# A change to a kernel

A Trainium2 kernel in Tile for eight cores. Each change is traced through the code before it is run; then its result is given, and at the end why.

## The inputs

From the reference program:

~~~python
kernel_name = 'mk_xattn_ffn_d1_seqx_r2_0ffeea'
~~~

The reference program's inputs, by name, type and shape, before any split over the cores:

~~~text
x: bfloat16 [4, 1024, 512]
ctx_1024: bfloat16 [4, 1024, 512]
L0_xattn_Wq: bfloat16 [512, 512]
L0_xattn_Wk: bfloat16 [512, 512]
L0_xattn_Wv: bfloat16 [512, 512]
L0_xattn_bv: bfloat16 [512]
L0_xattn_Wo: bfloat16 [512, 512]
L0_xattn_bo: bfloat16 [512]
L0_ffn_controller: bfloat16 [512, 32, 4]
L0_ffn_f1: bfloat16 [512, 32, 4, 32]
L0_ffn_bias: bfloat16 [32, 4, 32]
L0_ffn_f2: bfloat16 [32, 4, 32, 512]
~~~

## The kernel

This version passes the check below. Parts that the changes do not touch are left out, as marked.

~~~python
from collections import deque
import numpy as np
import ml_dtypes
import concourse.bass as bass
from concourse import mybir
from concourse.kernels.custom_comms.operand import get_peer_info
from concourse.libnrt import PhysicalAddress
from concourse.replica_groups import logical_to_physical_core_id
FP32 = mybir.dt.float32
BF16 = mybir.dt.bfloat16
ACT = mybir.ActivationFunctionType
ALU = mybir.AluOpType
AX = mybir.AxisListType
ENG = mybir.EngineType
SCALE = float(1.0 / np.sqrt(32.0))
# ... lines 16 to 18 left out
GROUPS = [list(range(8))]
C_BM = 0
C_REP = C_BM + 128
C_GM = C_REP + 1024
C_IND = C_GM + 256
# ... lines 24 to 30 stand in the diff
        "x": (pair, None, None),
        "ctx_1024": (pair, None, None),
        "L0_xattn_Wk": ("hbm", None),
        "L0_xattn_Wv": ("hbm", None),
        "L0_xattn_bv": ("hbm",),
    }
def _const_table():
    c = np.zeros((128, C_END), np.float32)
# ... lines 39 to 44 stand in the diff
    c[:, C_GM:C_IND] = (p % 8) == (t // 32)
    cc = np.arange(512)[None]
    for b in range(2):
        c[:, C_IND + 512 * b : C_IND + 512 * (b + 1)] = p == 16 * b + cc // 32
    c[:, C_ONE:C_TIE] = 1.0
    c[0, C_TIE:C_BD] = np.tile(np.linspace(0.0, 1e-6, 32, dtype=np.float32), 4)
# ... lines 51 to 64 left out
        for T in range(4):
# ... lines 66 to 69 left out
def kernel(tc, ins, outs):
# ... lines 71 to 75 left out
    bounce = nc.dram_tensor("own_bounce", [128, 8, 512], BF16)
# ... lines 77 to 82 left out
    ):
        clock = {"t": 0.0, "mm": 0}
        def mm_tile(dt=FP32):
            clock["mm"] += 1
            return pp.tile([128, 512], dt, name="mm", tag="mm", bufs=3)
        ident = wp.tile([128, 128], BF16, name="ident")
        cst = wp.tile([128, C_END], BF16, name="cst")
        msk = wp.tile([128, 2, 2, 64], BF16, name="msk")
        x_sb = wp.tile([128, 4, 512], BF16, name="x_sb")
        every = [wp.tile([128, 8, 512], BF16, name="every%d" % u) for u in range(3)]
# ... lines 93 to 95 left out
        woT = wp.tile([128, 4, 512], BF16, name="woT")
# ... lines 97 to 101 left out
        bo = wp.tile([128, 512], BF16, name="bo")
        ctl = wp.tile([128, 4, 128], BF16, name="ctl")
        bia = wp.tile([128, 128], BF16, name="bia")
        hs = nc.scalar.partition_id() % 2
# ... lines 106 to 116 left out
        f1 = wp.tile([128, 4, 4096], BF16, name="f1")
        f2 = wp.tile([128, 32, 512], BF16, name="f2")
        f1v = ins["L0_ffn_f1"].rearrange("(k p) e s f -> p k (e s f)", p=128)
        f2v = ins["L0_ffn_f2"].rearrange("e s f d -> (s f) e d")
        eps_t = wp.tile([128, 1], FP32, name="eps_t")
        nc.vector.memset(eps_t[:], EPS)
        xn = wp.tile([128, 4, 512], BF16, name="xn", tag="D")
        xnT = wp.tile([128, 4, 512], BF16, name="xnT", tag="E")
        QT = wp.tile([128, 4, 512], BF16, name="QT")
        KTs = [wp.tile([128, 2, 2, 512], BF16, name="KT%d" % i) for i in range(2)]
# ... lines 127 to 133 stand in the diff
        yout = wp.tile([128, 4, 512], BF16, name="yout")
        state = {"evac": 0}
        def evac(out_ap, in_ap, eng=None):
            if eng is None:
                state["evac"] += 1
                eng = "v" if state["evac"] % 2 else "s"
            if eng == "v":
                nc.vector.tensor_copy(out=out_ap, in_=in_ap)
            else:
                nc.scalar.copy(out=out_ap, in_=in_ap)
        def transpose8(dst, c0, srcs, eng=None):
            n = len(srcs)
            clock["mm"] += 1
            ps = pp.tile([128, 1024], BF16, name="mm", tag="mm", bufs=3)
            for i, src in enumerate(srcs):
                for k in range(4):
                    nc.tensor.transpose(ps[:, 512 * i + 128 * k : 512 * i + 128 * k + 128], src[:, 128 * k : 128 * k + 128], ident[:])
            evac(
                dst[:, :, c0 : c0 + 128 * n].rearrange("p k (i c) -> p i k c", i=n),
                ps[:, 0 : 512 * n].rearrange("p (i k c) -> p i k c", i=n, k=4), eng,
            )
        def ln_stats(src, Ts):
            n = len(Ts)
            mv = kp.tile([128, n, 2], FP32, name="mv%d" % n)
            for i, T in enumerate(Ts):
                st = kp.tile([128, 6], FP32, name="st", bufs=4)
                nc.vector.bn_stats(out=st[:], in_=src[:, T])
                nc.vector.bn_aggr(out=mv[:, i], in_=st[:])
            rs = kp.tile([128, n], FP32, name="rs%d" % n)
# ... lines 163 to 173 left out
        def q_proj(m, half, eng="v"):
            ps = mm_tile()
            c = slice(256 * half, 256 * half + 256)
            for k in range(4):
                nc.tensor.matmul(ps[:, 0:256], lhsT=wqT[:, k, 128 * m : 128 * m + 128], rhs=xnT[:, k, c], start=k == 0, stop=k == 3)
            evac(QT[:, m, c], ps[:, 0:256], eng)
            yield 0.55, 0.0, False
        def k_proj(m, c, eng=None):
            ps = mm_tile()
            for k in range(4):
                nc.tensor.matmul(
                    ps[:], lhsT=wkT[:, k, 128 * m : 128 * m + 128], rhs=ctxT[:, k, 512 * c : 512 * c + 512],
                    start=k == 0, stop=k == 3,
                )
                if k == 1:
                    yield 0.55, 0.0, True
            evac(KTs[0][:, c, m], ps[:], eng)
            yield 0.55, 0.0, False
        def v_proj(t2):
            ps = mm_tile()
            for u in range(2):
                t = 2 * t2 + u
                for k in range(4):
                    nc.tensor.matmul(
                        ps[:, 256 * u : 256 * u + 256], lhsT=ctxT[:, k, 128 * t : 128 * t + 128], rhs=wvT[:, k],
                        start=k == 0 and u == 0, stop=k == 3, skip_group_check=True,
                    )
                if u == 0:
                    yield 0.6, 0.0, True
            nc.vector.tensor_tensor(
                out=Vs[0][:, 2 * t2 : 2 * t2 + 2, :, 0:32],
                in0=ps[:].rearrange("p (u a c) -> p u a c", u=2, a=8),
# ... lines 206 to 269 stand in the diff
            def step(self):
                before = clock["mm"]
                r = next(self.gen, None)
                if r is None:
                    self.done = True
                    self.hold = None
                    return
                clock["t"] = max(clock["t"], self.ready) + r[0]
                self.ready = clock["t"] + r[1]
                if not r[2]:
                    self.hold = None
                elif self.hold is None:
                    self.hold = before
        def settle(streams, n, but=None):
            for st in streams:
                while st is not but and st.hold is not None and clock["mm"] + n - st.hold > 3:
                    st.step()
# ... lines 287 to 292 left out
        def run_filler(streams, until, heat=False):
            while clock["t"] < until:
# ... lines 295 to 299 left out
                else:
                    if not heat:
                        return
                    heater(min([until] + [st.ready for st in streams if not st.done and st.ready > clock["t"]]), streams)
        def attention(units, dues, streams, after, tail):
            pend = deque()
            pv = {}
# ... lines 307 to 350 stand in the diff
            ends = kp.tile([128, 4], FP32, name="ends", bufs=1)
            flat = recs[:].rearrange("p h m b a -> p (h m b a)")
            nc.vector.tensor_reduce(out=ends[:, 0:1], in_=flat, axis=AX.X, op=ALU.min)
            nc.vector.tensor_reduce(out=ends[:, 1:2], in_=flat, axis=AX.X, op=ALU.max)
# ... lines 355 to 360 left out
            with tc.collective(replica_groups=GROUPS, shared_outs=[flags[:]], sems=1) as cc:
                cc.remote_dma_broadcast_einops(flags[:], good[:], remote_sem=cc.sems[0], repeat="R p f -> S p R f")
                cc.wait_inc(cc.sems[0], 16, acquire=[flags[:]])
        def rows_in_range():
# ... lines 365 to 368 left out
            count = kp.tile([128, 1], mybir.dt.int32, name="count", bufs=1)
            nc.vector.tensor_copy(out=count[:], in_=ps[:, 0:1])
            return count
        def attention_with_max():
            with tc.For_i(0, 4, 1) as T:
# ... lines 374 to 380 stand in the diff
                    for a in range(4):
                        rr = 32 * a
                        ps = pp.tile([128, 1024], FP32, name="s", tag="s", bufs=2)
                        for c in range(2):
# ... lines 385 to 403 left out
                        po = pp.tile([128, 32], FP32, name="pv", tag="pv", bufs=1)
                        for k in range(8):
                            nc.tensor.matmul(
                                po[:], lhsT=prT[:, 128 * k : 128 * k + 128], rhs=Vs[m // 2][:, k, 4 * (m % 2) + a, 0:32],
                                start=k == 0, stop=k == 7,
                            )
                        nc.vector.tensor_scalar(out=at[:, rr : rr + 32], in0=po[:], scalar1=col[:, 3:4], scalar2=None, op0=ALU.mult)
# ... lines 411 to 602 stand in the diff
        def pair_exchange(part):
            K = [t[:, part] for t in KTs]
            V = [t[:, 4 * part : 4 * part + 4] for t in Vs]
            with tc.collective(replica_groups=GROUPS, shared_outs=[K[1], V[1]], sems=2, alternate_barrier_sems=True) as cc:
                for arm in tc.SwitchCoreId([ENG.Pool], n=256):
                    to = route(arm, arm.logical % 8 ^ 1)
                    kw = dict(pid=to.peer_pid, routing_id=to.peer_routing_id, dma_engine_mask=to.peer_dma_mask)
                    cc.remote_dma(K[1], K[0], remote_sem=cc.sems[0], **kw)
                    cc.remote_dma(V[1], V[0], remote_sem=cc.sems[1], **kw)
                for k in (2 * part, 2 * part + 1):
                    nc.gpsimd.memset(f1[0:1, k, 0:1], 0.0)
                    nc.sync.dma_start(out=f1[:, k], in_=f1v[:, k])
                for k in range(4 * part):
                    nc.gpsimd.memset(f2[0:1, 8 * k, 0:1], 0.0)
                    nc.sync.dma_start(out=f2[:, 8 * k : 8 * k + 8], in_=f2v[:, 8 * k : 8 * k + 8])
# ... lines 618 to 642 stand in the diff
                        for r in range(1, 8):
# ... lines 644 to 655 stand in the diff
            hp = nc.gpsimd.partition_id() % 2
            nc.gpsimd.dma_start(out=x_sb[96:128], in_=xv[3, bass.ds(hp, 1)].rearrange("o r T d -> (o r) T d"))
            nc.gpsimd.dma_start(out=ident[:], in_=eye[:, :])
            nc.gpsimd.dma_start(out=bo[:], in_=ins["L0_xattn_bo"][:].unsqueeze(0).broadcast_to([128, 512]))
# ... lines 660 to 667 left out
                nc.tensor.matmul(ps[:], lhsT=warm[:, 0:128], rhs=warm, start=True, stop=True)
            def xn_t(T, eng=None):
                transpose8(xnT, 128 * T, [xn[:, T], xn[:, T + 1]], eng)
            def ln(T):
# ... lines 672 to 679 stand in the diff
            def now(gen):
                for _ in gen:
                    pass
            def piece(cost, f, *a):
                f(*a)
                yield cost, 0.0, False
# ... lines 686 to 691 left out
            dues = deque()
            for due, gen in (
                (1, piece(0.0, pair_exchange, 0)),
                (2, q_proj(1, 0, "v")),
                (4, q_proj(2, 0, "v")),
                (5, piece(0.0, ln, 2)),
# ... lines 698 to 749 stand in the diff
~~~

## The check

Each version is built for the chip and then run in the instruction-level simulator with its race detector on. The run must end, and the outputs must be finite and agree with the reference within bounds. A version can fail by a data race, a semaphore race, a deadlock, NaN or inf, wrong values, a read of memory that it has not written, or a refusal by the build. The simulator fills memory that was never written with NaN and refuses most reads of bytes that still belong to an earlier tile. Tile gives a tile its slot at its first write; tiles of one tag take their slots in the order in which the code first writes them, while other ready work may be reordered; a deadlock over slots is found when the kernel is built. The race detector takes semaphore waits and drains, with what follows from them, as order. Queue order serves between TensorE's matmuls and transposes, except in the row-tile case below; on another engine it does not order a compute instruction's write after an earlier compute instruction's read, whatever the distance. It also counts as data races, when nothing orders them, two engines on one PSUM bank and 32-partition quadrant, reads included; two matmuls from different row tiles of one tiling mode into one bank and quadrant; and two Pool instructions in which different Q7 cores both read or both write the same 16 partitions, the cores being counted from each operand's start partition. A wait on an engine's compute instruction covers its earlier compute instructions. Most reads of SBUF or PSUM bytes last written under another tensor's name are refused, padding included.

## Change 1, to the kernel above

~~~diff
--- before.py
+++ after.py
@@ -24,7 +24,8 @@
 C_ONE = C_IND + 1024
 C_TIE = C_ONE + 128
 C_BD = C_TIE + 128
-C_END = C_BD
+C_HM = C_BD
+C_END = C_HM + 256
 def input_shard_spec():
     pair = ("core_a", "core_b")
     return {
@@ -39,6 +40,8 @@
     p = np.arange(128)[:, None]
     r = np.arange(128)[None]
     c[:, C_BM:C_REP] = (p // 32) == (r % 32) // 8
+    for u in range(2):
+        c[:, C_HM + 128 * u : C_HM + 128 * u + 128] = c[:, C_BM:C_REP] * (r % 8 // 4 == u)
     for q in range(8):
         c[:, C_REP + 128 * q : C_REP + 128 * (q + 1)] = p == 16 * q + 4 * (r // 32) + (r % 32) // 8
     t = np.arange(256)[None]
@@ -127,7 +130,6 @@
         Vs = [wp.tile([128, 8, 8, 33], BF16, name="V%d" % i) for i in range(2)]
         attnT = wp.tile([128, 4, 512], BF16, name="attnT")
         x1 = wp.tile([128, 4, 512], FP32, name="x1")
-        xb = wp.tile([128, 2, 512], FP32, name="xb")
         recs = wp.tile([128, 2, 4, 2, 4], FP32, name="recs")
         x2 = wp.tile([128, 4, 512], BF16, name="x2", tag="D")
         x2T = wp.tile([128, 4, 512], BF16, name="x2T", tag="E")
@@ -206,64 +208,74 @@
                 in1=bv[:].rearrange("p (a c) -> p a c", a=8).unsqueeze(1).broadcast_to([128, 2, 8, 32]), op=ALU.add,
             )
             yield 0.6, 0.0, False
-        def unit_qk(m, half, tp):
-            base = 256 * half
-            off = max(0, 128 * tp - base)
+        def columns(T, tp):
+            return (0 if T else 128 * tp), (128 if T else 256)
+        def key_blocks(T, tp):
+            if not T:
+                return [2 * tp, 2 * tp + 1], 0
+            if not tp:
+                return [0, 1, 2, 3], None
+            return ([4, 5], 0) if T == 2 else ([4, 5, 6, 7], 2)
+        def unit_qk(m, T, tp):
+            lo, hi = columns(T, tp)
             KT = KTs[m // 2]
-            s = [pp.tile([128, 2, 2, 256], FP32, name="s", tag="s", bufs=2) for _ in range(2)]
-            for u in range(2):
+            s = [pp.tile([128, 2, 512 // hi, hi], FP32, name="s", tag="s", bufs=2) for _ in range(2)]
+            for j, t in enumerate(key_blocks(T, tp)[0]):
                 for hd in range(4):
                     r = 32 * hd
-                    t = 2 * tp + u
                     nc.tensor.matmul(
-                        s[hd // 2][:, hd % 2, u, off:256],
+                        s[hd // 2][:, hd % 2, j, lo:hi],
                         lhsT=KT[r : r + 32, t // 4, m % 2, 128 * (t % 4) : 128 * (t % 4) + 128],
-                        rhs=QT[r : r + 32, m, base + off : base + 256],
+                        rhs=QT[r : r + 32, m, 128 * T + lo : 128 * T + hi],
                         start=True, stop=True, tile_position=(r, 0),
                     )
             return s
-        def unit_exp(m, half, tp, hp, s, pt):
-            off = max(0, 128 * tp - 256 * half)
+        def unit_exp(m, T, tp, hp, s, pt):
+            lo, hi = columns(T, tp)
+            n = len(key_blocks(T, tp)[0])
             hs = slice(2 * hp, 2 * hp + 2)
-            nc.scalar.activation(out=pt[:, hs, :, off:256], in_=s[:, :, :, off:256], func=ACT.Exp, scale=SCALE)
-        def unit_mask(m, half, tp, pt):
-            off = 128 * tp - 256 * half
-            if off < 0:
+            nc.scalar.activation(out=pt[:, hs, 0:n, lo:hi], in_=s[:, :, 0:n, lo:hi], func=ACT.Exp, scale=SCALE)
+        def unit_mask(m, T, tp, pt):
+            j = key_blocks(T, tp)[1]
+            if j is None:
                 return
-            eng = nc.vector if (m, half, tp) == (3, 1, 3) else nc.gpsimd
-            eng.memset(pt[:, :, 1, off : off + 64], 0.0)
+            lo = columns(T, tp)[0]
+            eng = nc.vector if (m, T) == (3, 3) else nc.gpsimd
+            eng.memset(pt[:, :, j + 1, lo : lo + 64], 0.0)
             for u in range(2):
-                c = off + 64 * u
+                c = lo + 64 * u
                 eng.tensor_tensor(
-                    out=pt[:, :, u, c : c + 64], in0=pt[:, :, u, c : c + 64],
-                    in1=msk[:, 1 if tp == 0 else 0, u].unsqueeze(1).broadcast_to([128, 4, 64]), op=ALU.mult,
+                    out=pt[:, :, j + u, c : c + 64], in0=pt[:, :, j + u, c : c + 64],
+                    in1=msk[:, 1 if not T and not tp else 0, u].unsqueeze(1).broadcast_to([128, 4, 64]), op=ALU.mult,
                 )
-        def unit_pv(m, half, tp, pt, pv):
-            off = max(0, 128 * tp - 256 * half)
+        def unit_pv(m, T, tp, pt, pv):
             V = Vs[m // 2]
-            nt = 2 * half + 2
-            for u in range(2):
-                t = 2 * tp + u
-                for sb in range(off // 128, 2):
+            ts = key_blocks(T, tp)[0]
+            lo, hi = columns(T, tp)
+            for j, t in enumerate(ts):
+                for c in range(lo, hi, 128):
+                    sb = c // 128
                     for a in range(4):
                         nc.tensor.matmul(
-                            pv[:, sb, a], lhsT=pt[:, a, u, 128 * sb : 128 * sb + 128], rhs=V[:, t, 4 * (m % 2) + a, :],
-                            start=(t == 0 and sb == 0 and a == 0), stop=(u == 1 and tp == min(nt - 1, 2 * half + sb)), skip_group_check=True,
+                            pv[:, sb, a], lhsT=pt[:, a, j, c : c + 128], rhs=V[:, t, 4 * (m % 2) + a, :],
+                            start=(t == 0 and sb == 0 and a == 0), stop=t == 2 * (T + sb) + 1, skip_group_check=True,
                         )
-        def unit_norm(m, half, pv):
-            rec = recs[:, half, m]
-            nc.vector.reciprocal(out=rec, in_=pv[:, :, :, 32])
+        def unit_norm(m, T, pv):
+            n = 1 if T else 2
+            rec = recs[:, T // 2, m, T % 2 : T % 2 + n]
+            nc.vector.reciprocal(out=rec, in_=pv[:, 0:n, :, 32])
             at = kp.tile([128, 2, 128], BF16, name="at")
             nc.vector.tensor_tensor(
-                out=at[:].rearrange("p b (a c) -> p b a c", a=4), in0=pv[:, :, :, 0:32],
-                in1=rec.unsqueeze(3).broadcast_to([128, 2, 4, 32]), op=ALU.mult,
+                out=at[:, 0:n].rearrange("p b (a c) -> p b a c", a=4), in0=pv[:, 0:n, :, 0:32],
+                in1=rec.unsqueeze(3).broadcast_to([128, n, 4, 32]), op=ALU.mult,
             )
             return at
-        def unit_out(m, half, at):
+        def unit_out(m, T, at):
+            n = 1 if T else 2
             ps = mm_tile(BF16)
-            for sb in range(2):
+            for sb in range(n):
                 nc.tensor.transpose(ps[:, 128 * sb : 128 * sb + 128], at[:, sb], ident[:])
-            evac(attnT[:, m, 256 * half : 256 * half + 256], ps[:, 0:256], "v")
+            evac(attnT[:, m, 128 * T : 128 * (T + n)], ps[:, 0 : 128 * n], "v")
         class Stream:
             def __init__(self, gen):
                 self.gen, self.ready, self.hold, self.done = gen, 0.0, None, False
@@ -307,44 +319,45 @@
             late = deque()
             act = 0.0
             def flush():
-                m, half, tp, pt = pend.popleft()
+                m, T, tp, pt = pend.popleft()
                 if tp == 0:
-                    pv[m, half] = pp.tile([128, 2, 4, 33], FP32, name="pv", tag="pv", bufs=1)
-                unit_pv(m, half, tp, pt, pv[m, half])
+                    pv[m, T] = pp.tile([128, 2, 4, 33], FP32, name="pv", tag="pv", bufs=1)
+                unit_pv(m, T, tp, pt, pv[m, T])
                 clock["t"] += 0.3
-                if tp == 2 * half + 1:
-                    late.append((m, half, unit_norm(m, half, pv.pop((m, half)))))
-                    after(m, half)
-            for i, (m, half, tp) in enumerate(units):
+                if tp == 1:
+                    late.append((m, T, unit_norm(m, T, pv.pop((m, T)))))
+            def put(m, T, at):
+                settle(streams, 1)
+                unit_out(m, T, at)
+                clock["t"] += 0.2
+                after(m, T)
+            for i, (m, T, tp) in enumerate(units):
                 while dues and dues[0][0] <= i:
                     st = dues.popleft()[1]
+                    st.ready = min(st.ready, clock["t"])
                     while not st.done:
                         settle(streams, 1, st)
                         st.step()
-                pt = kp.tile([128, 4, 2, 256], BF16, name="pt", bufs=3)
-                s = unit_qk(m, half, tp)
+                pt = kp.tile([128, 4, 4, 128] if T else [128, 4, 2, 256], BF16, name="pt", bufs=3)
+                s = unit_qk(m, T, tp)
                 for hp in range(2):
-                    unit_exp(m, half, tp, hp, s[hp], pt)
-                unit_mask(m, half, tp, pt)
-                full = 128 * tp - 256 * half <= 0
+                    unit_exp(m, T, tp, hp, s[hp], pt)
+                unit_mask(m, T, tp, pt)
+                lo, hi = columns(T, tp)
                 clock["t"] = max(clock["t"], act) + 0.4
-                act = clock["t"] + (2.05 if full else 1.2)
+                act = clock["t"] + (2.05 if (hi - lo) * len(key_blocks(T, tp)[0]) == 512 else 1.2)
                 if late:
-                    settle(streams, 1)
-                    unit_out(*late.popleft())
-                    clock["t"] += 0.2
+                    put(*late.popleft())
                 if len(pend) > 1:
                     flush()
-                pend.append((m, half, tp, pt))
-                print(i, clock, act, len(dues))
+                pend.append((m, T, tp, pt))
                 run_filler([st for _, st in dues] + streams, act - 0.3, True)
             while pend or late:
                 out = late.popleft() if late else None
                 if pend:
                     flush()
                 if out:
-                    settle(streams, 1)
-                    unit_out(*out)
+                    put(*out)
                 run_filler(tail if pend or late else [], clock["t"] + 1.0)
         flags = wp.tile([128, 8, 16], BF16, name="flags")
         def share_range_check():
@@ -374,7 +387,7 @@
                 rows = bass.ds(T * 128, 128)
                 hide = kp.tile([128, 1024], BF16, name="hide", tag="inner", bufs=1)
                 nc.sync.dma_start(out=hide[:], in_=causal[bass.ds(h * 128, 128), bass.ds(T * 1024, 1024)])
-                qs = kp.tile([128, 4, 128], BF16, name="qs", tag="perm")
+                qs = kp.tile([128, 4, 128], BF16, name="qs", tag="perm", bufs=1)
                 nc.vector.tensor_copy(out=qs[:], in_=QT[:, :, rows])
                 for m in range(4):
                     at = kp.tile([128, 128], BF16, name="at")
@@ -411,192 +424,248 @@
                     ps = mm_tile(BF16)
                     nc.tensor.transpose(ps[:, 0:128], at[:], ident[:])
                     nc.vector.tensor_copy(out=attnT[:, m, rows], in_=ps[:, 0:128])
-        def ffn_steps(half):
-            T0, c0 = 2 * half, 256 * half
-            Ts = (T0, T0 + 1)
-            if half:
-                sums = [pp.tile([128, 2, 512], FP32, name="s", tag="s", bufs=2)[:, 0] for _ in Ts]
-                for T, ps in zip(Ts, sums):
-                    nc.tensor.matmul(ps, lhsT=ident[:], rhs=x_sb[:, T], start=True, stop=False)
-                    nc.tensor.matmul(ps, lhsT=cst[0:1, C_ONE : C_ONE + 128], rhs=bo[0:1], start=False, stop=False)
-                    for k in range(3):
-                        nc.tensor.matmul(ps, lhsT=attnT[:, k, 128 * T : 128 * T + 128], rhs=woT[:, k], start=False, stop=False)
-                    yield 1.3, (0.0 if T == T0 else 1e9), False
-                for T, ps in zip(Ts, sums):
-                    nc.tensor.matmul(ps, lhsT=attnT[:, 3, 128 * T : 128 * T + 128], rhs=woT[:, 3], start=False, stop=True)
-            for i, T in enumerate(Ts):
-                if half:
-                    src = sums[i]
-                else:
-                    ps = mm_tile()
-                    for k in range(4):
-                        nc.tensor.matmul(ps[:], lhsT=attnT[:, k, 128 * T : 128 * T + 128], rhs=woT[:, k], start=k == 0, stop=k == 3)
-                        if k == 1:
-                            yield 0.6, 0.0, True
-                    src = x1[:, T]
-                    nc.vector.tensor_tensor(out=src, in0=ps[:], in1=xb[:, T], op=ALU.add)
-                st = kp.tile([128, 6], FP32, name="st", bufs=4)
-                nc.vector.bn_stats(out=st[:], in_=src)
-                mv = kp.tile([128, 2], FP32, name="mv1")
-                nc.vector.bn_aggr(out=mv[:], in_=st[:])
-                rs = kp.tile([128, 1], FP32, name="rs1")
-                nc.scalar.activation(out=rs[:], in_=mv[:, 1:2], func=ACT.Ln, bias=eps_t[:])
-                nc.scalar.activation(out=rs[:], in_=rs[:], func=ACT.Exp, scale=-0.5)
-                nc.vector.tensor_scalar(
-                    out=x2[:, T], in0=src, scalar1=mv[:, 0:1], scalar2=rs[:], op0=ALU.subtract, op1=ALU.mult,
-                )
-                if half:
-                    nc.scalar.copy(out=x1[:, T], in_=src)
-                if not half:
-                    yield 0.6, (0.0 if T == T0 else 3.4), False
-            if half:
-                yield 0.55, 2.2, False
-            perm = kp.tile([128, 256], BF16, name="perm")
+        def norm2(T, src):
+            st = kp.tile([128, 6], FP32, name="st", bufs=4)
+            nc.vector.bn_stats(out=st[:], in_=src)
+            mv = kp.tile([128, 2], FP32, name="mv1")
+            nc.vector.bn_aggr(out=mv[:], in_=st[:])
+            rs = kp.tile([128, 1], FP32, name="rs1")
+            nc.scalar.activation(out=rs[:], in_=mv[:, 1:2], func=ACT.Ln, bias=eps_t[:])
+            nc.scalar.activation(out=rs[:], in_=rs[:], func=ACT.Exp, scale=-0.5)
+            nc.vector.tensor_scalar(
+                out=x2[:, T], in0=src, scalar1=mv[:, 0:1], scalar2=rs[:], op0=ALU.subtract, op1=ALU.mult,
+            )
+        def residual(T, ps):
+            nc.tensor.matmul(ps, lhsT=ident[:], rhs=x_sb[:, T], start=True, stop=False)
+            nc.tensor.matmul(ps, lhsT=cst[0:1, C_ONE : C_ONE + 128], rhs=bo[0:1], start=False, stop=False)
+        def project(T, ps, ks):
+            for k in ks:
+                nc.tensor.matmul(ps, lhsT=attnT[:, k, 128 * T : 128 * T + 128], rhs=woT[:, k], start=False, stop=k == 3)
+        def choose(perm, T, n):
+            w = 128 * n
+            lg = mm_tile()
+            for k in range(4):
+                nc.tensor.matmul(lg[:, 0:w], lhsT=ctl[:, k], rhs=x2T[:, k, 128 * T : 128 * T + w], start=k == 0, stop=False)
+            nc.tensor.matmul(lg[:, 0:w], lhsT=cst[:, C_ONE : C_ONE + 128], rhs=cst[:, C_TIE : C_TIE + 128].unsqueeze(1).broadcast_to([128, n, 128]), start=False, stop=True)
+            gmax = kp.tile([128, 8], FP32, name="gmax")
+            lgv = lg[:, 0:w].rearrange("p (g t) -> p g t", t=32)
+            nc.vector.tensor_reduce(out=gmax[:, 0 : 4 * n], in_=lgv, axis=AX.X, op=ALU.max)
+            nc.vector.tensor_tensor(
+                out=perm[:, 0:w].rearrange("p (g t) -> p g t", t=32), in0=lgv,
+                in1=gmax[:, 0 : 4 * n].unsqueeze(2).broadcast_to([128, 4 * n, 32]), op=ALU.is_equal,
+            )
+        def turn(permT, perm, n):
+            ps = mm_tile(BF16)
+            for u in range(n):
+                nc.tensor.transpose(ps[:, 128 * u : 128 * u + 128], perm[:, 128 * u : 128 * u + 128], ident[:])
+            nc.vector.tensor_copy(out=permT[:, 0:n], in_=ps[:, 0 : 128 * n].rearrange("p (u c) -> p u c", u=n))
+        def dispatch(pss, permT, T, gs):
+            for k in range(4):
+                for a, g in enumerate(gs):
+                    r = 32 * (g % 4)
+                    nc.tensor.matmul(
+                        pss[a][:, 128 * k : 128 * k + 128], lhsT=x2[r : r + 32, T + g // 4, 128 * k : 128 * k + 128],
+                        rhs=permT[r : r + 32, g // 4], start=True, stop=True, tile_position=(r, 0),
+                    )
+        def experts2(pss, inner, q):
+            for v, ps in enumerate(pss):
+                for a in range(4):
+                    e = 4 * (q + v) + a
+                    nc.tensor.matmul(ps[32 * a : 32 * a + 32], lhsT=inner[:, e], rhs=f2[:, e], start=True, stop=True, tile_position=(0, 32 * a))
+        made = set()
+        shared = {}
+        def wait_for(key):
+            while key not in made:
+                yield 0.0, 0.5, False
+        def ffn_steps():
+            for T in range(2):
+                ps = mm_tile()
+                residual(T, ps[:])
+                project(T, ps[:], (0, 1))
+                yield 0.9, 0.0, True
+                project(T, ps[:], (2, 3))
+                nc.vector.tensor_copy(out=x1[:, T], in_=ps[:])
+                norm2(T, x1[:, T])
+                yield 0.55, (0.0 if T == 0 else 3.4), False
+            perm = kp.tile([128, 256], BF16, name="perm", bufs=1)
             permT = kp.tile([128, 2, 128], BF16, name="permT", bufs=1)
-            def choose(i, n):
-                w = 128 * n
-                lg = mm_tile()
-                for k in range(4):
-                    nc.tensor.matmul(
-                        lg[:, 0:w], lhsT=ctl[:, k], rhs=x2T[:, k, c0 + 128 * i : c0 + 128 * i + w], start=k == 0, stop=False,
-                    )
-                nc.tensor.matmul(lg[:, 0:w], lhsT=cst[:, C_ONE : C_ONE + 128], rhs=cst[:, C_TIE : C_TIE + 128].unsqueeze(1).broadcast_to([128, n, 128]), start=False, stop=True)
-                gmax = kp.tile([128, 8], FP32, name="gmax")
-                lgv = lg[:, 0:w].rearrange("p (g t) -> p g t", t=32)
-                nc.vector.tensor_reduce(out=gmax[:, 0 : 4 * n], in_=lgv, axis=AX.X, op=ALU.max)
-                nc.vector.tensor_tensor(
-                    out=perm[:, 128 * i : 128 * i + w].rearrange("p (g t) -> p g t", t=32), in0=lgv,
-                    in1=gmax[:, 0 : 4 * n].unsqueeze(2).broadcast_to([128, 4 * n, 32]), op=ALU.is_equal,
-                )
-            def turn(i, n):
-                ps = mm_tile(BF16)
-                for u in range(n):
-                    nc.tensor.transpose(ps[:, 128 * u : 128 * u + 128], perm[:, 128 * (i + u) : 128 * (i + u) + 128], ident[:])
-                nc.vector.tensor_copy(out=permT[:, i : i + n], in_=ps[:, 0 : 128 * n].rearrange("p (u c) -> p u c", u=n))
-            if half:
-                transpose8(x2T, 128 * T0, [x2[:, T0]], "s")
-                yield 0.35, 0.7, False
-                choose(0, 1)
-                yield 0.6, 0.3, False
-                transpose8(x2T, 128 * T0 + 128, [x2[:, T0 + 1]], "s")
-                yield 0.35, 0.7, False
-                turn(0, 1)
-                choose(1, 1)
-                yield 0.7, 0.2, False
-            else:
-                transpose8(x2T, 128 * T0, [x2[:, T] for T in Ts], "v")
-                yield 0.6, 0.8, False
-                choose(0, 2)
-                yield 0.7, 1.0, False
-                turn(0, 2)
-                yield 0.2, 0.5, False
-            pm = wp.tile([128, 8, 256], BF16, name="pm") if half else None
-            def combine_matrix(q2):
-                ps = mm_tile()
-                for v in range(2):
-                    q = 2 * q2 + v
-                    nc.tensor.matmul(
-                        ps[:, 256 * v : 256 * v + 256], lhsT=cst[:, C_REP + 128 * q : C_REP + 128 * q + 128], rhs=perm[:],
-                        start=True, stop=True,
-                    )
-                nc.vector.tensor_tensor(
-                    out=pm[:, 2 * q2 : 2 * q2 + 2], in0=ps[:].rearrange("p (v c) -> p v c", v=2),
-                    in1=cst[:, C_GM : C_GM + 256].unsqueeze(1).broadcast_to([128, 2, 256]), op=ALU.mult,
-                )
+            transpose8(x2T, 0, [x2[:, T] for T in range(2)], "v")
+            yield 0.6, 0.8, False
+            choose(perm, 0, 2)
+            yield 0.7, 1.0, False
+            turn(permT, perm, 2)
+            yield 0.2, 0.5, False
             disp = wp.tile([128, 8, 4, 128], BF16, name="disp", tag="C")
             for g in range(0, 8, 2):
-                if half:
-                    if g == 4:
-                        turn(1, 1)
-                        combine_matrix(0)
-                        combine_matrix(1)
-                    big = pp.tile([128, 2, 512], FP32, name="s", tag="s", bufs=2)
-                    pss = [big[:, 0], big[:, 1]]
-                else:
-                    pss = [mm_tile()[:], mm_tile()[:]]
-                for k in range(4):
-                    for a in range(2):
-                        r = 32 * ((g + a) % 4)
-                        nc.tensor.matmul(
-                            pss[a][:, 128 * k : 128 * k + 128], lhsT=x2[r : r + 32, T0 + g // 4, 128 * k : 128 * k + 128],
-                            rhs=permT[r : r + 32, g // 4], start=True, stop=True, tile_position=(r, 0),
-                        )
-                if half:
-                    evac(disp[:, g : g + 2].rearrange("p a k c -> p a (k c)"), big[:], "v" if g == 2 else "s")
-                    if g > 2:
-                        combine_matrix(g // 2)
-                else:
-                    for a in range(2):
-                        evac(disp[:, g + a].rearrange("p k c -> p (k c)"), pss[a], "v")
-                yield 0.5, (0.3 if half else 0.6), False
+                pss = [mm_tile()[:], mm_tile()[:]]
+                dispatch(pss, permT, 0, (g, g + 1))
+                for a in range(2):
+                    evac(disp[:, g + a].rearrange("p k c -> p (k c)"), pss[a], "v")
+                yield 0.5, 0.6, False
             inner = kp.tile([128, 32, 32], BF16, name="inner", bufs=1)
             for b in range(2):
                 ps = mm_tile()
                 for e in range(16):
+                    ee = 16 * b + e
                     for k in range(4):
-                        ee = 16 * b + e
                         nc.tensor.matmul(
                             ps[:, 32 * e : 32 * e + 32], lhsT=f1[:, k, 128 * ee : 128 * ee + 128],
                             rhs=disp[:, :, k, 4 * ee : 4 * ee + 4].rearrange("p g s -> p s g"), start=(e == 0 and k == 0), stop=False, skip_group_check=True,
                         )
-                    if e % 4 == 3 and (half == 0 or e == 7):
-                        yield 0.35, 0.0, True
+                    if e % 4 == 3:
+                        yield 0.4, 0.0, True
                 nc.tensor.matmul(ps[:], lhsT=bia[:], rhs=cst[:, C_IND + 512 * b : C_IND + 512 * b + 512], start=False, stop=True, skip_group_check=True)
                 nc.vector.scalar_tensor_tensor(
                     out=inner[:, 16 * b : 16 * b + 16].rearrange("p (a e) c -> p a (e c)", a=4),
                     in0=ps[:].rearrange("p (a c) -> p a c", a=4), scalar=0.0,
                     in1=cst[:, C_BM:C_REP].unsqueeze(1).broadcast_to([128, 4, 128]), op0=ALU.max, op1=ALU.mult,
                 )
-                yield 0.35, (1.3 if b else 0.0), False
+                yield 0.3, (1.3 if b else 0.0), False
+            made.add("first 0")
+            inter = wp.tile([128, 8, 512], BF16, name="inter")
+            for q in range(0, 8, 2):
+                pss = [mm_tile()[:], mm_tile()[:]]
+                experts2(pss, inner, q)
+                for v in range(2):
+                    evac(inter[:, q + v], pss[v], "v")
+                if q % 4:
+                    nc.sync.dma_start(
+                        out=bounce[:].rearrange("(q c) g d -> (c g) q d", q=8)[:, q - 2 : q + 2], in_=inter[:, q - 2 : q + 2],
+                    )
+                yield 0.7, 0.7, False
+            made.add("second 0")
+            sets = wp.tile([128, 8, 512], BF16, name="sets", tag="S")
+            for i in range(2):
+                nc.sync.dma_start(out=sets[64 * i : 64 * i + 64], in_=bounce[64 * i : 64 * i + 64])
+            yield 0.0, 6.5, False
+            for T in range(2):
+                ps = mm_tile()
+                for j in range(4):
+                    nc.tensor.matmul(
+                        ps[32 * j : 32 * j + 32], lhsT=perm[:, 128 * T + 32 * j : 128 * T + 32 * j + 32], rhs=sets[:, 4 * T + j],
+                        start=True, stop=True, tile_position=(0, 32 * j),
+                    )
+                nc.vector.tensor_tensor(out=yout[:, T], in0=ps[:], in1=x1[:, T], op=ALU.add)
+                yield 0.5, 0.0, False
+        def tile_steps(T):
+            u, last = T - 2, T == 3
+            if last:
+                ps = pp.tile([128, 2, 512], FP32, name="s", tag="s", bufs=2)[:, 0]
+                residual(T, ps)
+                project(T, ps, range(3))
+                yield 1.3, 1e9, False
+                project(T, ps, (3,))
+                norm2(T, ps)
+                nc.scalar.copy(out=x1[:, T], in_=ps)
+                yield 0.3, 2.4, False
+            else:
+                ps = mm_tile()
+                residual(T, ps[:])
+                project(T, ps[:], (0, 1))
+                yield 0.9, 0.0, True
+                project(T, ps[:], (2, 3))
+                nc.vector.tensor_copy(out=x1[:, T], in_=ps[:])
+                norm2(T, x1[:, T])
+                yield 0.55, 3.4, False
+            perm = kp.tile([128, 128], BF16, name="perm%d" % T, bufs=1)
+            permT = kp.tile([128, 1, 128], BF16, name="permT%d" % T, bufs=1)
+            transpose8(x2T, 128 * T, [x2[:, T]], "s" if last else "v")
+            yield 0.3, 0.7, False
+            choose(perm, T, 1)
+            yield 0.4, 0.7, False
+            turn(permT, perm, 1)
+            yield 0.1, 0.5, False
+            if not last:
+                yield from wait_for("first 0")
+                shared["disp"] = wp.tile([128, 8, 4, 128], BF16, name="disp", tag="C")
+                made.add("disp")
+            else:
+                yield from wait_for("disp")
+            disp = shared["disp"][:, 4 * u : 4 * u + 4]
+            if last:
+                pss = [mm_tile()[:], mm_tile()[:]]
+                pss += [pp.tile([128, 2, 512], FP32, name="s", tag="s", bufs=2)[:, 0] for _ in range(2)]
+                dispatch(pss, permT, T, range(4))
+                for a in range(4):
+                    evac(disp[:, a].rearrange("p k c -> p (k c)"), pss[a], "sv"[a % 2])
+                yield 0.4, 0.0, False
+            else:
+                for g in range(0, 4, 2):
+                    pss = [mm_tile()[:], mm_tile()[:]]
+                    dispatch(pss, permT, T, (g, g + 1))
+                    for a in range(2):
+                        evac(disp[:, g + a].rearrange("p k c -> p (k c)"), pss[a], "v")
+                    yield 0.5, 0.6, False
+            pm = wp.tile([128, 8, 128], BF16, name="pm%d" % T)
+            def combine_matrix(q4):
+                ps = mm_tile()
+                for v in range(4):
+                    q = 4 * q4 + v
+                    nc.tensor.matmul(
+                        ps[:, 128 * v : 128 * v + 128], lhsT=cst[:, C_REP + 128 * q : C_REP + 128 * q + 128], rhs=perm[:],
+                        start=True, stop=True,
+                    )
+                nc.vector.tensor_tensor(
+                    out=pm[:, 4 * q4 : 4 * q4 + 4], in0=ps[:].rearrange("p (v c) -> p v c", v=4),
+                    in1=cst[:, C_GM + 128 * u : C_GM + 128 * u + 128].unsqueeze(1).broadcast_to([128, 4, 128]), op=ALU.mult,
+                )
+            for q4 in range(2):
+                combine_matrix(q4)
+                yield 0.3, (0.5 if q4 else 0.0), False
+            if last:
+                yield from wait_for("second 2")
+            else:
+                yield from wait_for("second 0")
+            inner = kp.tile([128, 32, 32], BF16, name="inner", bufs=1)
+            g0 = 4 * u
+            for b in range(2):
+                ps = mm_tile()
+                for e in range(16):
+                    ee = 16 * b + e
+                    for k in range(4):
+                        nc.tensor.matmul(
+                            ps[:, 32 * e : 32 * e + 32].rearrange("p (s g) -> p s g", g=8)[:, :, g0 : g0 + 4],
+                            lhsT=f1[:, k, 128 * ee : 128 * ee + 128], rhs=disp[:, :, k, 4 * ee : 4 * ee + 4].rearrange("p g s -> p s g"),
+                            start=(e == 0 and k == 0), stop=False, skip_group_check=True,
+                        )
+                    if e % 4 == 3 and not last:
+                        yield 0.4, 0.0, True
+                nc.tensor.matmul(ps[:], lhsT=bia[:], rhs=cst[:, C_IND + 512 * b : C_IND + 512 * b + 512], start=False, stop=True, skip_group_check=True)
+                nc.vector.scalar_tensor_tensor(
+                    out=inner[:, 16 * b : 16 * b + 16].rearrange("p (a e) c -> p a (e c)", a=4),
+                    in0=ps[:].rearrange("p (a c) -> p a c", a=4), scalar=0.0,
+                    in1=cst[:, C_HM + 128 * u : C_HM + 128 * u + 128].unsqueeze(1).broadcast_to([128, 4, 128]), op0=ALU.max, op1=ALU.mult,
+                )
+                yield (1.6 if last else 0.2), (0.9 if b else 0.0), False
+            made.add("first %d" % T)
+            if last:
+                yield from wait_for("all 2")
             inter = wp.tile([128, 8, 512], BF16, name="inter")
             sums = []
-            def combine(u, qs):
-                if len(sums) <= u:
+            def combine(qs):
+                if not sums:
                     sums.append(mm_tile())
                 for q in qs:
-                        nc.tensor.matmul(sums[u][:], lhsT=pm[:, q, 128 * u : 128 * u + 128], rhs=inter[:, q], start=q == 0, stop=q == 7)
+                    nc.tensor.matmul(sums[0][:], lhsT=pm[:, q], rhs=inter[:, q], start=q == 0, stop=q == 7)
             for q in range(0, 8, 2):
-                if half:
-                    big = pp.tile([128, 2, 512], FP32, name="s", tag="s", bufs=2)
-                    pss = [big[:, 0], big[:, 1]]
+                if last:
+                    both = pp.tile([128, 2, 512], FP32, name="s", tag="s", bufs=2)
+                    experts2([both[:, 0], both[:, 1]], inner, q)
+                    evac(inter[:, q : q + 2], both[:], "sv"[q // 2 % 2])
+                    if q > 2:
+                        combine((q - 4, q - 3))
+                    yield 0.8, 0.0, True
                 else:
                     pss = [mm_tile()[:], mm_tile()[:]]
-                for v in range(2):
-                    for a in range(4):
-                        e = 4 * (q + v) + a
-                        nc.tensor.matmul(
-                            pss[v][32 * a : 32 * a + 32], lhsT=inner[:, e], rhs=f2[:, e], start=True, stop=True, tile_position=(0, 32 * a),
-                        )
-                if half:
-                    evac(inter[:, q : q + 2], big[:], "sv"[q // 2 % 2])
-                else:
+                    experts2(pss, inner, q)
                     for v in range(2):
                         evac(inter[:, q + v], pss[v], "vs"[v])
-                    if q % 4:
-                        nc.sync.dma_start(
-                            out=bounce[:].rearrange("(q c) g d -> (c g) q d", q=8)[:, q - 2 : q + 2], in_=inter[:, q - 2 : q + 2],
-                        )
-                if half and q > 2:
-                    combine(0, (q - 4, q - 3))
-                yield 0.8, (0.0 if half else 0.4), half == 1
-            if not half:
-                sets = wp.tile([128, 8, 512], BF16, name="sets", tag="S")
-                for i in range(2):
-                    nc.sync.dma_start(out=sets[64 * i : 64 * i + 64], in_=bounce[64 * i : 64 * i + 64])
-                yield 0.0, 6.5, False
-            for u in range(2):
-                if half:
-                    combine(u, range(4 if u == 0 else 0, 8))
-                    ps = sums[u]
-                else:
-                    ps = mm_tile()
-                    for j in range(4):
-                        nc.tensor.matmul(
-                            ps[32 * j : 32 * j + 32], lhsT=perm[:, 128 * u + 32 * j : 128 * u + 32 * j + 32], rhs=sets[:, 4 * u + j],
-                            start=True, stop=True, tile_position=(0, 32 * j),
-                        )
-                nc.vector.tensor_tensor(out=yout[:, T0 + u], in0=ps[:], in1=x1[:, T0 + u], op=ALU.add)
-                yield 0.5, 0.0, False
+                    yield 0.7, 0.7, False
+            made.add("second %d" % T)
+            combine(range(4 if last else 0, 8))
+            nc.vector.tensor_tensor(out=yout[:, T], in0=sums[0][:], in1=x1[:, T], op=ALU.add)
+            yield 2.1, 0.0, False
+            made.add("all %d" % T)
         def route(arm, r):
             phys = logical_to_physical_core_id(arm.logical - arm.logical % 8 + r, arm.node_id_4)
             return get_peer_info(arm.pa, PhysicalAddress.from_phys(phys, node_id=arm.node_id_4))
@@ -618,25 +687,19 @@
                 cc.wait_inc(cc.sems[0], 16, acquire=[K[1]])
                 cc.wait_inc(cc.sems[1], 16, acquire=[V[1]])
         ov = out.rearrange("b (T j two r) d -> T j r b two d", T=4, j=4, two=2, r=32)
-        def gather(half):
-            if not half:
-                every[3:] = [wp.tile([128, 8, 512], BF16, name="every3", tag="S")]
-            slots = every[2 * half : 2 * half + 2]
-            with tc.collective(replica_groups=GROUPS, shared_outs=[e[:] for e in slots], sems=2, alternate_barrier_sems=True) as cc:
-                for u in range(2):
-                    src = yout[:, 2 * half + u]
+        def gather(Ts):
+            slots = [every[T % 3] for T in Ts]
+            with tc.collective(replica_groups=GROUPS, shared_outs=[e[:] for e in slots], sems=len(Ts), alternate_barrier_sems=True) as cc:
+                for u, T in enumerate(Ts):
                     all8 = slots[u]
                     for arm in tc.SwitchCoreId([ENG.Pool], n=256):
                         me = arm.logical % 8
                         if me:
                             to = route(arm, 0)
                             cc.remote_dma(
-                                all8[:, me], src, remote_sem=cc.sems[u],
+                                all8[:, me], yout[:, T], remote_sem=cc.sems[u],
                                 pid=to.peer_pid, routing_id=to.peer_routing_id, dma_engine_mask=to.peer_dma_mask,
                             )
-                            if not half:
-                                nc.gpsimd.memset(all8[:], 0.0)
-                                nc.gpsimd.memset(every[2 + u][:], 0.0)
                             continue
                         cc.wait_entry_barrier(synchronizes=[all8[:]])
                         total = 0
@@ -644,12 +707,12 @@
                             phys = logical_to_physical_core_id(arm.logical + r, arm.node_id_4)
                             frm = PhysicalAddress.from_phys(phys, node_id=arm.node_id_4)
                             total += bin(get_peer_info(frm, arm.pa).peer_dma_mask).count("1")
-                        nc.gpsimd.tensor_copy(out=all8[:, 0], in_=src)
+                        nc.gpsimd.tensor_copy(out=all8[:, 0], in_=yout[:, T])
                         cc.wait_inc(cc.sems[u], total, acquire=[all8[:]])
                     for j in range(4):
                         for w in range(2):
                             nc.sync.dma_start(
-                                out=ov[2 * half + u, j, :, :, w],
+                                out=ov[T, j, :, :, w],
                                 in_=all8[32 * j : 32 * j + 32].rearrange("p (b two) d -> p b two d", two=2)[:, :, w],
                             )
         with tc.manual_schedule(engines={ENG.PE, ENG.Pool}):
@@ -672,8 +735,6 @@
                 mv, rs = ln_stats(x_sb, (T, T + 1))
                 ln_apply(xn, x_sb, (T, T + 1), mv, rs)
             ln(0)
-            for T in range(2):
-                nc.gpsimd.tensor_tensor(out=xb[:, T], in0=x_sb[:, T], in1=bo[:], op=ALU.add)
             nc.gpsimd.dma_start(out=cst[:], in_=consts[:, :])
             nc.gpsimd.dma_start(out=ctl[:], in_=ins["L0_ffn_controller"].rearrange("(k p) e s -> p k (e s)", p=128))
             nc.gpsimd.dma_start(out=bia[0:32], in_=ins["L0_ffn_bias"].rearrange("e s f -> e (s f)"))
@@ -698,52 +759,59 @@
                 (6, q_proj(3, 0, "v")),
                 (8, piece(0.6, xn_t, 2, "v")),
                 (8, q_proj(0, 1, "v")),
-                (10, k_proj(0, 1, "v")),
-                (11, k_proj(1, 1, "v")),
-                (12, v_proj(2)),
-                (12, v_proj(3)),
-                (12, piece(0.0, pair_exchange, 1)),
-                (12, q_proj(1, 1, "v")),
-                (16, q_proj(2, 1, "v")),
-                (20, q_proj(3, 1, "v")),
+                (9, k_proj(0, 1, "v")),
+                (10, k_proj(1, 1, "v")),
+                (10, v_proj(2)),
+                (10, v_proj(3)),
+                (10, piece(0.0, pair_exchange, 1)),
+                (10, q_proj(1, 1, "v")),
+                (12, q_proj(2, 1, "v")),
+                (14, q_proj(3, 1, "v")),
             ):
                 dues.append((due, Stream(gen)))
-            units = [(m, 0, tp) for m in range(4) for tp in range(2)] + [(m, 1, tp) for m in range(4) for tp in range(4)]
-            small = Stream(ffn_steps(0))
-            small.ready = 1e9
-            def after(m, half):
-                if (m, half) == (3, 0):
-                    print("SMALL", clock)
-                    small.ready = clock["t"] + 2.0
-            big = Stream(ffn_steps(1))
-            attention(units, dues, [small], after, [big])
+            units = [(m, T, tp) for T in (0, 2, 3) for m in range(4) for tp in range(2)]
+            small, mid, big = Stream(ffn_steps()), Stream(tile_steps(2)), Stream(tile_steps(3))
+            small.ready = mid.ready = 1e9
+            def after(m, T):
+                if m == 3 and T < 3:
+                    (mid if T else small).ready = clock["t"] + 0.6
+            def clear(i):
+                nc.vector.memset(every[i // 2][:, 4 * (i % 2) : 4 * (i % 2) + 4], 0.0)
+            for i in range(6):
+                st = Stream(piece(0.0, clear, i))
+                st.ready = 1e9
+                dues.append((14 + i, st))
+            attention(units, dues, [small, mid], after, [big])
             big.ready = clock["t"]
-            print("ATT", clock)
-            sent, count = False, None
-            n = 0
+            print("ATT", clock, made, small.done, mid.done)
+            streams = [big, mid, small]
+            sent, count = [], None
             while not big.done:
-                if small.done or big.ready <= clock["t"] + 0.05:
-                    settle([small], 2)
-                    big.step()
-                    n += 1
-                elif small.ready <= clock["t"] + 0.05:
-                    settle([big], 2)
-                    small.step()
+                for st in streams:
+                    if not st.done and st.ready <= clock["t"] + 0.05:
+                        settle(streams, 4, st)
+                        st.step()
+                        break
                 else:
-                    clock["t"] = min(big.ready, small.ready)
-                if n >= 6 and small.done and not sent:
-                    sent = True
+                    clock["t"] = min(st.ready for st in streams if not st.done)
+                if small.done and not sent:
+                    sent.append(0)
+                    gather((0, 1))
                     share_range_check()
-                    gather(0)
-                if n >= 16 and sent and count is None:
+                if mid.done and sent == [0]:
+                    sent.append(2)
+                    gather((2,))
                     count = rows_in_range()
-            print("END", clock, n, small.done, sent)
-            assert sent and count is not None
-            gather(1)
+            print("END", clock, sent)
+            assert len(sent) == 2
+            gather((3,))
             safe = nc.values_load(count[0:1, 0:1], min_val=0, max_val=128)
             with tc.If(safe < 128, preferred_fallthrough_block=False):
                 attention_with_max()
-                for half in range(2):
-                    for _ in ffn_steps(half):
+                for gen in (ffn_steps(), tile_steps(2)):
+                    for _ in gen:
                         pass
-                    gather(half)
+                gather((0, 1))
+                for _ in tile_steps(3):
+                    pass
+                gather((2, 3))
~~~

### Trace

1. Hunks in order.
 - Constants: `C_HM` begins at C_BD, so `cst` widens by 256 bf16 columns. The table gains the C_BM mask split by `r % 8 // 4`.
 - `xb` is removed.
 - The attention unit changes from (m, half, tp) to (m, T, tp) with T in 0, 2, 3. This alters `s`, `pt`, `pv`, `recs` and `attnT` indices.
 - `put` calls `unit_out` and `after`. Due streams get a clamped `ready`.
 - `qs` shares tag perm, now bufs=1.
 - `ffn_steps` serves tiles 0 and 1 only. `tile_steps(T)` serves 2 and 3, with tags C, inner, inter, pm2/pm3, mm, s.
 - `gather(Ts)` uses `every[T % 3]`. Pool memsets go, and Vector `clear` pieces replace them.
 - Dues, streams and fallback are reordered.

2. Scores. For T=0 the tile is [128,2,2,256]; for T=2,3 `hi`=128 gives [128,2,4,128]. Either way each `hd % 2` plane is 512 fp32, one bank. Do row tiles share a bank? hd 0..3 go to (s0,0), (s0,1), (s1,0), (s1,1), four banks, one per row tile. Exp reads `0:n, lo:hi`, exactly what was written: T=2 tp=1 has blocks 4,5, n=2, columns 0:128.

3. Causal coverage. T=0: tp0 has blocks 0,1 over columns 0:256, tp1 has 2,3 over 128:256. T=2: 0-3, then 4,5 with mask j=0. T=3: 0-3, then 4-7 with mask j=2, which is blocks 6,7. The diagonal blocks of tile T are 2T and 2T+1, so this is right. PV: start is at t=0, sb=0, a=0 only; other columns find clear bits and overwrite. Stop `t == 2 * (T + sb) + 1` gives 1, 3, 5, 7.

4. Norm. `recs[:, T // 2, m, T % 2 : T % 2 + n]` covers [0,m,0:2], [1,m,0:1], [1,m,1:2], so the later min/max reads a full `recs`. `attnT` columns are 0:256, 256:384, 384:512.

5. Inputs by unit index (24 units). i=8 (0,2,0) needs q_proj(0,1), due 8. i=9 needs k_proj(0,1), due 9. i=11 needs k_proj(1,1), due 10. Unit 9 is flushed at i=11, and v_proj(2) is due 10. i=12 and i=14 need q_proj(2,1) and (3,1), due 12 and 14. i=13 reads the second part of KTs[1], exchanged at 10. All precede their readers.

6. Could tags E or C deadlock? `x2T` shares E with `xnT`, whose last reader is q_proj(3,1). (3,0,1) is flushed at i=9 and put at i=10, so `small` starts after that, with four projection steps and a 3.4 gap before `transpose8(x2T...)`. `[st for _, st in dues] + streams` lists dues first, though the choosing lines of run_filler are left out. The two remaining q_proj of 0.55 each should therefore go ahead. If `disp`'s tag C is that of ctxT, its PE readers are forced at the start of i=10, ahead of that put.

7. Slots with bufs=1 shared by three streams. `inner` of tile 2 follows `wait_for("second 0")`, set after all `experts2` matmuls of `ffn_steps`, which read `inner`; tile 3 follows "second 2". `inter` of tile 2 comes after tile 0's bounce DMAs are issued; tile 3's follows "all 2", after combine. `disp` follows "first 0", and tile 3 uses the same tile's other half. No slot is claimed ahead of a reader emitted later.

8. PSUM mm, three slots. `settle(streams, 4, st)` makes mm + 4 - hold > 3 for any held stream, so at most one stream is held at a step. Held regions of `small` and `mid` open no further tile. `big`'s held region opens one, `sums`, while the others are unheld. In the tail `settle` may not know `small`'s hold, but `big`'s first step takes only an s tile, so no mm slot is needed.

9. The tail. After i=23 pend holds units 22,23 and late holds (2,3). The first pass flushes 22, puts (2,3), then lets `big` read `attnT` k 0..2 of T=3: written. k=3 follows `big.ready = clock["t"]`, after the last put.

10. Strided inner matmul. Tile 2 writes g 0..3 of each 8. Does the mask read unwritten PSUM? The first matmul clears bits of the whole bank, and `nc.tensor.matmul(ps[:], lhsT=bia[:]...` covers all 512 columns. The Trainium skill's PSUM page states that a strided output sets bits only on addressed columns and that a flagless matmul overwrites where clear. The other columns hold bias, zeroed by C_HM with r%8 = g. Finite and right.

11. Dispatch and combine. Tile 3 uses two mm and two s tiles, one bank per row tile 0,32,64,96. `pm` masks with C_GM slice 128u, where t//32 = 4u+j, matching partitions c*8+g. Combine runs q=0,1, then 2,3, then 4..7, with start at 0 and stop at 7.

12. Residual: K=1 `bo[0:1]` and identity times `x_sb` replace the fp32 `xb`; the operands are the same bf16 values. Start is only on the first matmul. No reader of `xb` is left in the printed lines.

13. Gather. Who writes `every` on cores 1..7 before the output DMA reads it? `clear(i)` covers both halves of three tiles, dues 14..19; `ready` 1e9 is clamped when forced, and 19 < 24. On core 0 peers' writes come after the memsets through the collective's `shared_outs` and entry barrier. Tile 3 reuses `every[0]` after its DMAs in a new collective declaring it. Whether the barrier signal waits for a Vector write is in the collective's code, unprinted; the declaration is what orders it.

14. Pool and PE over cores. Order everywhere: gather(0,1), share, gather(2), gather(3). `rows_in_range` on PE waits for flags, which need only earlier work of every core. No cycle. The branch value comes from exchanged flags.

15. `assert len(sent) == 2`: `big` needs "all 2", which ends `mid` in the same step. `small` waits 6.5 after "second 0", while `mid` still has about 4.5 of inner and 5.6 of experts with 0.7 gaps, so `small` finishes first.

16. Space: `xb` frees 4096 bytes; `cst` adds 512; pm2+pm3 equal the old pm; perm2/3 and permT2/3 add about 1 KiB. No net growth.

17. Fallback: `made` is full, so no wait loops, and `shared["disp"]` is replaced by tile 2 before tile 3 reads it. Gathers use every 0,1 then 2,0, all distinct within one call.

18. Forecast: no fault is found. The riskiest new access is peers' writes into `every` after the Vector memset, closed by `shared_outs=[e[:] for e in slots]` and the entry barrier. Next is the tag E order, which rests on dues being listed first. The version should pass.

Verdict before the run: it passes the check (chance of passing: 71 in 100).

### Result

The version passed the check.

## Why change 1 passed

A near version read memory that it had not written, or went out of bounds:

~~~text
concourse.bass_interp.WorkerFailure: Worker process crashed during simulation: 8 (exit code 1)
Worker 8 raised RuntimeError: Attempt to read data for sbuf tensor every0_109 (id: 10) accessed memory that's uninitialized
~~~

From that version to this one:

~~~diff
--- before.py
+++ after.py
@@ -335,4 +335,5 @@
                 while dues and dues[0][0] <= i:
                     st = dues.popleft()[1]
+                    st.ready = min(st.ready, clock["t"])
                     while not st.done:
                         settle(streams, 1, st)
@@ -777,4 +778,8 @@
             def clear(i):
                 nc.vector.memset(every[i // 2][:, 4 * (i % 2) : 4 * (i % 2) + 4], 0.0)
+            for i in range(6):
+                st = Stream(piece(0.0, clear, i))
+                st.ready = 1e9
+                dues.append((14 + i, st))
             attention(units, dues, [small, mid], after, [big])
             big.ready = clock["t"]
~~~

The easiest place to break was the destination of the gathers on cores other than 0. There nothing arrives: the arm only sends slice `me` to core 0 and continues. Yet after the join every core runs `nc.sync.dma_start(out=ov[T, j, :, :, w], in_=all8[...` over the whole of `every[T % 3]`. The change removes the Pool fills `nc.gpsimd.memset(all8[:], 0.0)` and `nc.gpsimd.memset(every[2 + u][:], 0.0)`, so those bytes need another writer.

The writer is `clear`, and what makes it run is the loop `for i in range(6):` that puts each piece on `dues` at `14 + i`, that is 14 to 19. All six are reached, since `units` has 24 entries. Pieces 0 and 1 cover the halves of `every[0]`, 2 and 3 of `every[1]`, 4 and 5 of `every[2]`.

The near version defines `clear` but never queues it. Its message names `every0_109` as uninitialized on worker 8; in the printed lines only that output DMA reads `every`. The companion line `st.ready = min(st.ready, clock["t"])` keeps a forced piece's 1e9 from being carried into `clock["t"]` by `step`.

The deciding rule, that a read of unwritten SBUF memory like this output DMA's is refused, comes from the message.

On a chip. No chip run of this version is shown, and a pass in the simulator leaves that open.

The trace in hindsight. The forecast was right, and step 13 decided it: it asked who writes `every` on cores 1..7 and closed it with `clear(i)`, dues 14..19, and the clamp of 1e9.

Step 18 then calls the riskiest access "peers' writes into `every` after the Vector memset"; the near run failed elsewhere, on a read of `every` that had no memset before it.

Step 16 holds: recounted, 512 for `cst`, 512 for perm2/3 and 512 for permT2/3 make 1536 bytes, below the freed 4096.

Step 6 rested on left-out filler lines and an assumed tag for ctxT, step 13 on unprinted barrier code, step 15 on estimated times. The pass settles these doubts for this build and for the simulator.

To carry over. When a change moves the fill of a buffer that some cores only read, check that the new fill is actually queued, covers every slice, and comes before the read on those cores.
